# A change to a kernel

A Trainium2 kernel in raw Bass. Each change is traced through the code before it is run; then its result is given, and at the end why.

## The inputs

From the reference program:

~~~python
kernel_name = 'mk_gnn_ffn_d1_gnn_r8_6e23d5'
~~~

The reference program's inputs, by name, type and shape:

~~~text
x: float32 [6250, 256]
src: int32 [100000]
dst: int32 [100000]
edge_attr_256: float32 [100000, 256]
L0_gnn_W1: float32 [512, 256]
L0_gnn_b1: float32 [256]
L0_gnn_W2: float32 [256, 256]
L0_gnn_b2: float32 [256]
L0_gnn_W3: float32 [256, 256]
L0_gnn_b3: float32 [256]
L0_ffn_W_fx: float32 [256, 512]
L0_ffn_b_fx: float32 [512]
L0_ffn_W_x: float32 [256, 512]
L0_ffn_b_x: float32 [512]
L0_ffn_W_slice: float32 [64, 64]
L0_ffn_b_slice: float32 [64]
L0_ffn_W_q: float32 [64, 64]
L0_ffn_W_k: float32 [64, 64]
L0_ffn_W_v: float32 [64, 64]
L0_ffn_W_out: float32 [512, 256]
L0_ffn_b_out: float32 [256]
L0_ffn_temperature: float32 [1, 8, 1, 1]
~~~

## The kernel

This version passes the check below. Parts that the changes do not touch are left out, as marked.

~~~python
from contextlib import ExitStack
import concourse.bass as bass
from concourse import mybir
F32 = mybir.dt.float32
BF16 = mybir.dt.bfloat16
I32 = mybir.dt.int32
ALU = mybir.AluOpType
ACT = mybir.ActivationFunctionType
AX = mybir.AxisListType
P = 128
UNROLL = 4
WINDOW = 64
ROWS_PER_PART = 2
GROUP = P * ROWS_PER_PART
CHUNK_GROUPS = 4
SPLIT = 2
WHOLE = CHUNK_GROUPS - SPLIT
EPS_LN = 1e-5
EPS_NORM = 1e-5
CREDIT = 16
def past(t, n):
    return not isinstance(t, int) or t >= n
def before(t, n):
    return not isinstance(t, int) or t < n
def run_steps(eng, step, total, peel_front, loop_trips):
    first = peel_front * UNROLL
    for t in range(first):
        step(t, t % UNROLL, t // UNROLL)
    with eng.Fori(peel_front, peel_front + loop_trips) as i:
        for s in range(UNROLL):
            step(i * UNROLL + s, s, i)
    for t in range((peel_front + loop_trips) * UNROLL, total):
        step(t, t % UNROLL, t // UNROLL)
def build(nc, x, dst, edges, w1, b1, w2, b2, w3, b3, w_fx, b_fx, w_x, b_x, w_slice, b_slice,
          w_q, w_k, w_v, w_out, b_out, temperature, out):
    N, F = x.shape
    E = edges.shape[0]
    KF = F // P
    H = temperature.shape[1]
    D, G = w_slice.shape
    S = H * G
    PAIRS = S // P
    TILES = -(-N // P)
    NPAD = TILES * P
    LAST_ROWS = N - (TILES - 1) * P
    GROUPS = -(-E // GROUP)
    LAST_EDGES = E - (GROUPS - 1) * GROUP
    LAST_PARTS = LAST_EDGES // ROWS_PER_PART
    CHUNKS = -(-GROUPS // CHUNK_GROUPS)
    CHUNK_EDGES = CHUNK_GROUPS * GROUP
    FULL_CHUNKS = E // CHUNK_EDGES
    TAIL_GROUPS = GROUPS - FULL_CHUNKS * CHUNK_GROUPS
    EDGE_TRIPS = FULL_CHUNKS // UNROLL
    GTILES = -(-GROUPS // P)
    FULL_GTILES = GROUPS // P
    WIDE = 488
    WIDES = -(-(N + WINDOW) // WIDE)
    AGG = WIDE * WIDES
    SCALE = float(D) ** -0.5
    assert F == KF * P and P == 2 * G and D == G and S == 512 and AGG >= N + WINDOW
    assert LAST_EDGES % ROWS_PER_PART == 0 and 2 * EDGE_TRIPS == TILES - 1
    MLP_CHUNKS = (TILES - 1) // 4
    with ExitStack() as ctx:
        def sb(name, shape, dt=F32):
            return ctx.enter_context(nc.sbuf_tensor(name, shape, dt))
        def sem(name):
            return ctx.enter_context(nc.semaphore(name))
        x_sb = sb("x_sb", [P, TILES, F])
# ... lines 69 to 78 left out
        def part(start, size):
            return ring_mem[:, start:start + size]
# ... lines 81 to 109 left out
        SPL = SPLIT * ROWS_PER_PART
        HOT = WHOLE * ROWS_PER_PART
# ... lines 112 to 122 left out
        xn = sb("xn", [P, UNROLL, F])
        xo = xn
        vw = xn[:, :, :]
        ln_t = sb("ln_t", [P, KF, 2 * P])
        w1a_sb = sb("w1a_sb", [P, KF, F])
# ... lines 128 to 150 left out
        bn6 = sb("bn6", [P, UNROLL, 6])
        mv1 = sb("mv1", [P, 2, 2])
        var_e = sb("var_e", [P, UNROLL])
        rstd1 = sb("rstd1", [P, 2])
# ... lines 155 to 168 left out
        ps = ctx.enter_context(nc.psum_tensor("ps", [P, 8, 512], F32))
# ... lines 170 to 192 left out
        bn_done = sem("bn_done")
# ... lines 194 to 196 left out
        xn1_ready = sem("xn1_ready")
        ln_tp = sem("ln_tp")
        ln_t_ready = sem("ln_t_ready")
        h1x_psum = sem("h1x_psum")
        h1x_ready = sem("h1x_ready")
# ... lines 202 to 248 left out
        def upper(v):
            return v.bitcast(BF16)[:, 1::2]
        def tiles_of(t0, n):
            return x_sb[:, bass.ds(t0, n), :]
        @block.sync
        def _(sp):
# ... lines 255 to 264 left out
            sp.dma_start(dst_i[whole:whole + 1, FULL_GTILES, LAST_EDGES:GROUP],
                         row[:, E - (GROUP - LAST_EDGES):E]).then_inc(dst_in, 16)
            def chunk(c, s, i):
                if past(c, UNROLL):
                    sp.wait_ge(sums_ready, c - UNROLL + 1)
                if before(c, FULL_CHUNKS):
                    sp.dma_start(ring[:, s].rearrange("p g k f -> p g (k f)"),
                                 edges[bass.ds(c * CHUNK_EDGES, CHUNK_EDGES), :].rearrange(
                                     "(g p k) f -> p g (k f)", p=P, k=ROWS_PER_PART)).then_inc(edge_in[s], 16)
                else:
                    e0 = FULL_CHUNKS * CHUNK_EDGES
                    e1 = (GROUPS - 1) * GROUP
                    sp.dma_start(ring[:, s, 0:TAIL_GROUPS - 1].rearrange("p g k f -> p g (k f)"),
                                 edges[e0:e1, :].rearrange("(g p k) f -> p g (k f)", p=P,
                                                           k=ROWS_PER_PART)).then_inc(edge_in[s], 16)
                    sp.dma_start(ring[0:LAST_PARTS, s, TAIL_GROUPS - 1].rearrange("p k f -> p (k f)"),
                                 edges[e1:E, :].rearrange("(p k) f -> p (k f)",
                                                          k=ROWS_PER_PART)).then_inc(edge_in[s], 16)
                if s == 0 and before(c, FULL_CHUNKS - 1):
                    if past(c, UNROLL):
                        sp.wait_ge(x_in, i * 16)
                    sp.dma_start(tiles_of(i * 2, 2),
                                 x[bass.ds(i * (2 * P), 2 * P), :].rearrange("(t p) f -> p t f", p=P)
                                 ).then_inc(x_in, 16)
            run_steps(sp, chunk, CHUNKS, 1, EDGE_TRIPS - 1)
            sp.wait_ge(x_clear, 1)
            sp.dma_start(x_sb[0:LAST_ROWS, TILES - 1, :], x[(TILES - 1) * P:N, :]).then_inc(x_tail_in, 16)
            sp.wait_ge(edges_done, 1)
            far = sp.value_load(far_i[0:1, 0:1], min_val=0, max_val=1)
            def reload(g, parts):
                sp.wait_ge(gen_group, g + 1)
                rows = bass.ds(g * GROUP, parts * ROWS_PER_PART)
                sp.dma_start(ring[0:parts, 0, 0].rearrange("p k f -> p (k f)"),
                             edges[rows, :].rearrange("(p k) f -> p (k f)", k=ROWS_PER_PART)).then_inc(gen_e_in, 16)
                sp.dma_start(g_dst[0:parts, :],
                             dst[rows].rearrange("(p k) -> p k", k=ROWS_PER_PART)).then_inc(gen_d_in, 16)
# ... lines 301 to 308 left out
            sp.dma_start(w3_sb, w3.rearrange("(k p) n -> p k n", p=P)).then_inc(w23_in, 16)
            sp.wait_ge(h1x_ready, 2 * (EDGE_TRIPS + 1))
            sp.dma_start(wx, w_x.rearrange("(k p) n -> p k n", p=P)).then_inc(fold_in, 16)
            sp.dma_start(bx_col, b_x.rearrange("(j p) -> p j", p=P), allow_slow_non_contiguous=True).then_inc(fold_in, 16)
# ... lines 313 to 328 left out
            def store(t, s, i):
                if s % 2 == 1:
                    sp.wait_ge(y_ready, t + 1)
                    sp.dma_start(out[bass.ds((t - 1) * P, 2 * P), :].rearrange("(t p) f -> p t f", p=P),
                                 o_sb[:, s - 1:s + 1, :]).then_inc(y_out[s // 2], 16)
                elif isinstance(t, int) and t == TILES - 1:
                    sp.wait_ge(y_ready, TILES)
                    sp.dma_start(out[t * P:N, :], o_sb[0:LAST_ROWS, s, :]).then_inc(y_out[0], 16)
            run_steps(sp, store, TILES, 0, MLP_CHUNKS)
            sp.wait_ge(y_out[0], 16 * (MLP_CHUNKS + 1))
            sp.wait_ge(y_out[1], 16 * MLP_CHUNKS)
        @block.gpsimd
        def _(pool):
# ... lines 342 to 351 left out
            pool.iota(row_no[:, :], [[0, 1]], base=0, channel_multiplier=1,
                      allow_small_or_imprecise_dtypes=True).then_inc(consts, 1)
            pool.memset(agg[:, 1, :], 0.0).then_inc(agg_clear, 1)
            pool.memset(x_sb[:, TILES - 1, :], 0.0).then_inc(x_clear, 1)
            pool.wait_ge(consts, 7)
            def rstd(mv, dest, n, ready, tiles_ready, step_sem, done, count):
                pool.wait_ge(ready, tiles_ready)
                pool.tensor_tensor(var_e[:, 0:n], mv, eps[:, 0:n], ALU.add).then_inc(step_sem, 1)
                pool.wait_ge(step_sem, count)
                pool.tensor_tensor(dest, var_e[:, 0:n], half[:, 0:n], ALU.pow).then_inc(done, 1)
            def ln_pair(i, n):
                rstd(mv1[:, 0:n, 1], rstd1[:, 0:n], n, mv1_ready, i * 2 + n, var1_ready, rstd1_ready, i + 1)
            def low_part(c, b, parts, rows):
                pool.wait_ge(rest_ready, c + 1)
                if past(c, 2):
                    pool.wait_ge(sums_ready, c - 1)
                v = rest[0:parts, b, 0:rows, :].rearrange("p k f -> p (k f)")
                pool.tensor_tensor(low[0:parts, b, 0:rows, :].rearrange("p k f -> p (k f)"), v, upper(v),
                                   ALU.subtract).then_inc(low_ready, 1)
            def chunk(c, s, i):
                if before(c, FULL_CHUNKS - 2):
                    low_part(c + 2, s % 2, P, SPL)
                elif c == FULL_CHUNKS - 2:
                    low_part(c + 2, s % 2, LAST_PARTS, (TAIL_GROUPS - WHOLE) * ROWS_PER_PART)
                if s == 0 and before(c, FULL_CHUNKS - 1):
                    ln_pair(i, 2)
            low_part(0, 0, P, SPL)
            low_part(1, 1, P, SPL)
            run_steps(pool, chunk, CHUNKS, 0, EDGE_TRIPS - 1)
            ln_pair(EDGE_TRIPS, 1)
            pool.wait_ge(h1x_ready, 2 * (EDGE_TRIPS + 1))
            pool.memset(blk_s, 0.0).then_inc(blk_clear, 1)
            pool.wait_ge(edges_done, 2)
            pool.wait_ge(b3_in, 16)
            def add_b3(i, n):
                pool.tensor_tensor(tiles_of(i * 4, n), tiles_of(i * 4, n),
                                   b3_bc.unsqueeze(1).broadcast_to([P, n, F]), ALU.add).then_inc(xb3_ready, 1)
            def rstd_chunk(i, n):
                rstd(mv4[:, 0:n, 1], rstd2[:, bass.ds(i * 4, n)], n, mv2_ready, i * 4 + n, var2_ready,
                     rstd2_ready, i + 1)
            add_b3(0, 4)
            add_b3(1, 4)
            rstd_chunk(0, 4)
            with pool.Fori(1, MLP_CHUNKS - 1) as i:
                add_b3(i + 1, 4)
                pool.wait_ge(rstd2_ready, i)
                rstd_chunk(i, 4)
            add_b3(MLP_CHUNKS, 1)
            pool.wait_ge(rstd2_ready, MLP_CHUNKS - 1)
# ... lines 401 to 405 left out
            def soft_step(t, s, i):
                if past(t, 1) and before(t, TILES + 1):
                    pool.wait_ge(sw_ready, t)
                    pool.wait_ge(sw_summed, t)
                    pool.tensor_tensor(sw_sum, sw_sum, soft[:, (s - 1) % UNROLL, :], ALU.add).then_inc(sw_summed, 1)
                if before(t, TILES):
                    pool.wait_ge(max_ready, t + 1)
                    v = soft[:, s, :].rearrange("p (h g) -> p h g", h=H)
                    pool.tensor_tensor(v, v, mx[:, s, :].unsqueeze(2).broadcast_to([P, H, G]),
                                       ALU.subtract).then_inc(shifted, 1)
            run_steps(pool, soft_step, TILES + 1, 1, (TILES - 1) // UNROLL - 1)
            pool.wait_ge(sw_tp, TILES)
            pool.wait_ge(sw_summed, TILES + 1)
            pool.memset(v_blk, 0.0).then_inc(att_clear, 1)
            pool.memset(a_blk, 0.0).then_inc(att_clear, 1)
            pool.wait_ge(late_in, 16 * 9)
            pool.wait_ge(att_t, 8)
            def residual(t, s, i):
                if past(t, UNROLL):
                    pool.wait_ge(y_ready, t - UNROLL + 1)
                pool.tensor_tensor(xo[:, s, :], x_sb[:, bass.ds(t, 1), :].rearrange("p a f -> p (a f)"),
                                   bout_bc, ALU.add).then_inc(xo_ready, 1)
            run_steps(pool, residual, TILES, 1, MLP_CHUNKS - 1)
        @block.scalar
        def _(act):
            act.dma_start(w1a_sb[:, :, :], w1[0:F, :].rearrange("(k p) n -> p k n", p=P)).then_inc(mlp_in, 16)
            act.dma_start(b1_sb[:, :], b1.rearrange("(m p) -> p m", p=P), allow_slow_non_contiguous=True).then_inc(mlp_in, 16)
            act.dma_start(b2_sb[:, :], b2.rearrange("(m p) -> p m", p=P), allow_slow_non_contiguous=True).then_inc(mlp_in, 16)
            act.wait_ge(mlp_in, 16 * 3)
            def ln_pair(i, n):
                act.wait_ge(ln_tp, i + 1)
                act.activation(ln_t[:, :, 0:n * P], ps[:, 4, :].rearrange("p (k c) -> p k c", k=KF)[:, :, 0:n * P],
                               ACT.Copy).then_inc(ln_t_ready, 1)
                act.wait_ge(h1x_psum, i + 1)
                for m in range(KF):
                    act.activation(h1x[:, m, bass.ds(i * 2 * P, n * P)], ps[:, 5, m * 256:m * 256 + n * P],
                                   ACT.Identity, bias=b1_sb[:, m:m + 1]).then_inc(h1x_ready, 1)
            with act.Fori(0, EDGE_TRIPS) as i:
                ln_pair(i, 2)
            ln_pair(EDGE_TRIPS, 1)
            def relus(i, cols):
                act.wait_ge(h1_sum, i + 1)
                act.activation(h1_t[:, :, 0:cols], h1_t[:, :, 0:cols], ACT.Relu).then_inc(h1_ready, 1)
                act.wait_ge(l2_psum, i + 1)
                for m in range(KF):
                    act.activation(h2_t[:, m, 0:cols], ps[:, 2 + m, 0:cols], ACT.Relu,
                                   bias=b2_sb[:, m:m + 1]).then_inc(h2_ready, 1)
            with act.Fori(0, MLP_CHUNKS) as i:
                relus(i, 4 * P)
            relus(MLP_CHUNKS, P)
            def copy_xn_t(t, b):
                act.wait_ge(tp_ready, t + 1)
                act.activation(xn_t[:, b], ps[:, 2 + b, 0:2 * P].rearrange("p (k n) -> p k n", k=KF),
                               ACT.Copy).then_inc(xn_t_ready, 1)
            def soft_step(t, s, i):
                if past(t, 3):
                    act.wait_ge(sw_tp, t - 2)
                    act.activation(sw_t[:, :, bass.ds((t - 3) * P, P)],
                                   ps[:, 6 + (s - 3) % 2, :].rearrange("p (j n) -> p j n", j=PAIRS),
                                   ACT.Copy).then_inc(sw_t_ready, 1)
                if before(t, TILES - 1):
                    if past(t, 1):
                        act.wait_ge(logits_ready, t)
                    copy_xn_t(t + 1, (s + 1) % 2)
                if before(t, TILES):
                    act.wait_ge(shifted, t + 1)
                    act.activation(soft[:, s, :], soft[:, s, :], ACT.Exp).then_inc(exp_ready, 1)
            copy_xn_t(0, 0)
            run_steps(act, soft_step, TILES + 3, 2, (TILES - 1) // UNROLL - 2)
            act.wait_ge(att_clear, 1)
            act.wait_ge(att_t, 4)
# ... lines 477 to 479 left out
            def stage_step(t, s, i):
                if past(t, UNROLL):
                    act.wait_ge(y_psum, t - UNROLL + 1)
                act.activation(stage[:, s, :].rearrange("p (j n) -> p j n", j=PAIRS),
                               sw_t[:, :, bass.ds(t * P, P)], ACT.Copy).then_inc(staged, 1)
            act.wait_ge(att_t, 8)
            run_steps(act, stage_step, TILES, 1, MLP_CHUNKS - 1)
        @block.vector
        def _(dve):
            done = [0]
            def then(ins):
                ins.then_inc(prep_v, 1)
                done[0] += 1
                return done[0]
# ... lines 494 to 498 left out
            for t in range(GTILES):
                n = then(dve.tensor_scalar(rel_g[:, t, :], dst_f[:, t, :], base_col[:, t:t + 1], None, ALU.subtract))
            dve.wait_ge(prep_v, n)
            dve.wait_ge(prep_v, then(dve.tensor_reduce(far_col[:, :], rel_g, AX.X, ALU.max)))
            then(dve.tensor_reduce(far_one[:, :], far_col[:, :], AX.X, ALU.max))
            dve.wait_ge(prep_t, 1)
            for k in range(ROWS_PER_PART):
                for t in range(GTILES):
                    n = min(P, CHUNKS * CHUNK_GROUPS - t * P)
                    then(dve.tensor_copy(rel[:, t * P:t * P + n, k], ps[:, 6 + k, t * P:t * P + n]))
            dve.wait_ge(prep_t, 2)
            then(dve.tensor_copy(base_i[0:1, :], ps[0:1, 5, :]))
            dve.wait_ge(prep_v, then(dve.tensor_reduce(far_col[0:1, 0:1], ps[0:1, 4, 0:P], AX.X, ALU.max)))
            table = then(dve.tensor_scalar(far_i[0:1, 0:1], far_col[0:1, 0:1], float(WINDOW), None, ALU.is_ge))
            dve.wait_ge(prep_v, table)
            dve.wait_ge(agg_clear, 2)
            dve.wait_ge(consts, 7)
            dve.tensor_scalar(row_ok[:, :], row_no[:, :], float(LAST_ROWS), None, ALU.is_lt).then_inc(groups_added, CREDIT)
            base_regs = [dve.alloc_register(f"base{n}") for n in range(UNROLL * CHUNK_GROUPS)]
            base_of = [None] * len(base_regs)
            def one_hot(dest, c, first, n, done):
                where = rel[:, bass.ds(c * CHUNK_GROUPS + first, n), :].rearrange("p g k -> p (g k)")
                shape = [P, n * ROWS_PER_PART, WINDOW]
                dve.tensor_tensor(dest, iota_w[:, :].unsqueeze(1).broadcast_to(shape),
                                  where.unsqueeze(2).broadcast_to(shape), ALU.is_equal).then_inc(done, 1)
            def hot_whole(c, b):
                one_hot(hot_f[:, b], c, 0, WHOLE, hot_ready)
            def hot_parts(c, b):
                one_hot(hot_b[:, b], c, WHOLE, SPLIT, hot_ready)
            def c_buf(s):
                return s % 2
            def split_rest(c, s, i, parts, rows, loads):
                dve.wait_ge(edge_in[s], i * 16 + loads * 16)
                v = ring[0:parts, s, WHOLE:, :, :].rearrange("p g k f -> p (g k f)")[:, 0:rows * F]
                dve.tensor_tensor(rest[0:parts, c_buf(s), 0:rows, :].rearrange("p k f -> p (k f)"), v, upper(v),
                                  ALU.subtract).then_inc(rest_ready, 1)
            def norm_stats(i, n):
                for a in range(n):
                    dve.bn_stats(bn6[:, a, :], x_sb[:, bass.ds(i * 2 + a, 1), :].rearrange("p a f -> p (a f)")
                                 ).then_inc(bn_done, 1)
                dve.wait_ge(bn_done, i * 2 + n)
                dve.tensor_copy(carrier[:, :], bn6[:, 0, 0:1])
                for a in range(n):
                    dve.bn_aggr(mv1[:, a, :], bn6[:, a, :]).then_inc(mv1_ready, 1)
            def norm_rows(i, n):
                dve.wait_ge(rstd1_ready, i + 1)
                for a in range(n):
                    dve.tensor_scalar(xn[:, a, :], x_sb[:, bass.ds(i * 2 + a, 1), :].rearrange("p a f -> p (a f)"),
                                      mv1[:, a, 0:1], rstd1[:, a:a + 1], ALU.subtract, ALU.mult).then_inc(xn1_ready, 1)
            def chunk(c, s, i):
                if s == 0:
                    dve.load(base_regs, base_i[0:1, bass.ds(i * (UNROLL * CHUNK_GROUPS), UNROLL * CHUNK_GROUPS)])
                    for n, r in enumerate(base_regs):
                        base_of[n] = dve.snap(r, min_val=0, max_val=N)
                dve.wait_ge(sums_ready, c + 1)
                ahead = []
                if before(c, FULL_CHUNKS - 2):
                    trip = i if s < 2 else i + 1
                    ahead.append(lambda: split_rest(c + 2, (s + 2) % UNROLL, trip, P, SPL, 1))
                elif c == FULL_CHUNKS - 2:
                    ahead.append(lambda: split_rest(c + 2, (s + 2) % UNROLL, (c + 2) // UNROLL, LAST_PARTS,
                                                    (TAIL_GROUPS - WHOLE) * ROWS_PER_PART, 2))
                if before(c, CHUNKS - 2):
                    ahead.append(lambda: hot_whole(c + 2, s % 2))
                    ahead.append(lambda: hot_parts(c + 2, s % 2))
                for g in range(CHUNK_GROUPS if before(c, FULL_CHUNKS) else TAIL_GROUPS):
                    dve.wait_ge(groups_added, c * CHUNK_GROUPS + (CREDIT + g))
                    win = agg[:, :, bass.ds(base_of[s * CHUNK_GROUPS + g], WINDOW)]
                    dve.tensor_tensor(win, win, ps[:, s, g * P:(g + 1) * P].rearrange("p (h n) -> p h n", h=KF),
                                      ALU.add).then_inc(groups_added, 1)
                    if ahead:
                        ahead.pop(0)()
                if before(c, FULL_CHUNKS - 1):
                    if s == 0:
                        dve.wait_ge(x_in, i * 16 + 16)
                        norm_stats(i, 2)
                    if s == 1:
                        norm_rows(i, 2)
            for c in range(2):
                hot_whole(c, c)
                split_rest(c, c, 0, P, SPL, 1)
                hot_parts(c, c)
            run_steps(dve, chunk, CHUNKS, 0, EDGE_TRIPS - 1)
            dve.wait_ge(x_tail_in, 16)
            norm_stats(EDGE_TRIPS, 1)
            norm_rows(EDGE_TRIPS, 1)
            dve.wait_ge(groups_added, CREDIT + GROUPS)
            dve.drain().then_inc(edges_done, 1)
            far = dve.value_load(far_i[0:1, 0:1], min_val=0, max_val=1)
            with dve.If(far > 0):
                for n in range(512 // WINDOW):
                    dve.tensor_scalar(g_iota[:, n * WINDOW:(n + 1) * WINDOW], iota_w[:, :], float(n * WINDOW), None,
                                      ALU.add).then_inc(gen_v, 1)
                dve.wait_ge(gen_v, 8)
                dve.drain().then_inc(gen_group, 1)
                PER_GROUP = 3 + WIDES
                def far_group(g, parts):
                    step = g * PER_GROUP + 8
                    dve.wait_ge(gen_d_in, g * 16 + 16)
                    dve.tensor_copy(g_abs[0:parts, :], g_dst[0:parts, :]).then_inc(gen_v, 1)
                    dve.tensor_scalar(g_cov[0:parts, :], rel[0:parts, bass.ds(g, 1), :].rearrange("p g k -> p (g k)"),
                                      float(WINDOW), float(4 * AGG), ALU.is_lt, ALU.mult).then_inc(gen_v, 1)
                    dve.wait_ge(gen_v, step + 2)
                    dve.tensor_tensor(g_abs[0:parts, :], g_abs[0:parts, :], g_cov[0:parts, :], ALU.add).then_inc(gen_v, 1)
                    for w in range(WIDES):
                        dve.wait_ge(gen_v, step + (3 + w))
                        dve.tensor_scalar(g_win[0:parts, :], g_abs[0:parts, :], float(w * WIDE), None,
                                          ALU.subtract).then_inc(gen_v, 1)
                        dve.wait_ge(gen_v, step + (4 + w))
                        for k in range(ROWS_PER_PART):
                            dve.tensor_scalar(g_hot[0:parts, k, :], g_iota[0:parts, :], g_win[0:parts, k:k + 1], None,
                                              ALU.is_equal).then_inc(gen_hot, 1)
                        dve.wait_ge(gen_sums, g * WIDES + (w + 1))
                        view = agg[:, :, w * WIDE:(w + 1) * WIDE]
                        last = dve.tensor_tensor(view, view, ps[:, 0:2, 0:WIDE], ALU.add)
                        last.then_inc(groups_added, 1)
                        dve.wait_ge(groups_added, g * WIDES + (CREDIT + GROUPS + w + 1))
                    dve.memset(g_cov, 0.0).then_inc(gen_group, 1)
# ... lines 617 to 620 left out
            def add_h1(i, cols):
                dve.wait_ge(l1_psum, i + 1)
                dve.tensor_tensor(h1_t[:, :, 0:cols], ps[:, 0:2, 0:cols], h1x[:, :, bass.ds(i * 4 * P, cols)],
                                  ALU.add).then_inc(h1_sum, 1)
            def residual(i, n):
                if past(i, 1):
                    dve.wait_ge(var2_ready, i)
                dve.wait_ge(xb3_ready, i + 1)
# ... lines 629 to 634 left out
                for a in range(n):
                    dve.bn_stats(bn6[:, a, :], x_sb[:, bass.ds(i * 4 + a, 1), :].rearrange("p a f -> p (a f)")
                                 ).then_inc(bn2_done, 1)
                dve.wait_ge(bn2_done, i * 4 + n)
                dve.tensor_copy(carrier[:, :], bn6[:, 0, 0:1])
                for a in range(n):
                    dve.bn_aggr(mv4[:, a, :], bn6[:, a, :]).then_inc(mv2_ready, 1)
                dve.wait_ge(mv2_ready, i * 4 + n)
                dve.tensor_copy(mean2[:, bass.ds(i * 4, n)], mv4[:, 0:n, 0]).then_inc(mean2_ready, 1)
            def heads(v):
                return v.rearrange("p (h g) -> p h g", h=H)
            folded = [0]
            def fold_step(ins):
                ins.then_inc(fold_v, 1)
                folded[0] += 1
                return folded[0]
            dve.wait_ge(h1x_ready, 2 * (EDGE_TRIPS + 1))
            add_h1(0, 4 * P)
            dve.wait_ge(fold_in, 16 * 6)
# ... lines 654 to 666 left out
            for k in range(KF):
                fold_step(dve.tensor_tensor(heads(wc[:, k, :]), heads(ps[:, 6 + k, :]), inv_all, ALU.mult))
            add_h1(MLP_CHUNKS, P)
            residual(MLP_CHUNKS - 1, 4)
            dve.wait_ge(fold_t, 3)
            dve.wait_ge(fold_v, fold_step(dve.tensor_tensor(heads(c_bc), heads(ps[:, 6, :]),
                                                            bsl_bc.unsqueeze(1).broadcast_to([P, H, G]), ALU.add)))
            dve.wait_ge(fold_v, fold_step(dve.tensor_tensor(heads(c_bc), heads(c_bc), inv_all, ALU.mult)))
            residual(MLP_CHUNKS, 1)
            dve.wait_ge(rstd2_ready, MLP_CHUNKS + 1)
            def normalise(t, s):
                if past(t, UNROLL):
                    dve.wait_ge(xn_used, t - UNROLL + 1)
                dve.tensor_scalar(xn[:, s, :], x_sb[:, bass.ds(t, 1), :].rearrange("p a f -> p (a f)"),
                                  mean2[:, bass.ds(t, 1)], rstd2[:, bass.ds(t, 1)], ALU.subtract, ALU.mult
                                  ).then_inc(xn2_ready, 1)
            def soft_step(t, s, i):
                if before(t, TILES - 1):
                    normalise(t + 1, (s + 1) % UNROLL)
                if past(t, 1):
                    r = (s - 1) % UNROLL
                    dve.wait_ge(exp_ready, t)
# ... lines 689 to 691 left out
                    dve.wait_ge(recip_ready, t)
                    if isinstance(t, int) and t == TILES:
                        dve.tensor_scalar(rc[:, r, :], rc[:, r, :], row_ok[:, 0:1], None, ALU.mult).then_inc(recip_ready, 1)
                        dve.wait_ge(recip_ready, t + 1)
                    dve.tensor_tensor(heads(soft[:, r, :]), heads(soft[:, r, :]),
                                      rc[:, r, :].unsqueeze(2).broadcast_to([P, H, G]), ALU.mult).then_inc(sw_ready, 1)
                if before(t, TILES):
                    dve.wait_ge(logits_ready, t + 1)
                    if past(t, UNROLL):
                        dve.wait_ge(sw_tp, t - UNROLL + 1)
                        dve.wait_ge(sw_summed, t - UNROLL + 2)
# ... lines 703 to 706 left out
            normalise(0, 0)
            run_steps(dve, soft_step, TILES + 1, 1, (TILES - 1) // UNROLL - 1)
            n_att = [0]
            def att_step(ins):
                ins.then_inc(att_v, 1)
                n_att[0] += 1
                return n_att[0]
# ... lines 714 to 719 left out
            att_step(dve.tensor_scalar(rnorm, norm, EPS_NORM, None, ALU.add))
            n = att_step(dve.tensor_tensor(nb, bfx_bc, norm.unsqueeze(2).broadcast_to([P, PAIRS, D]), ALU.mult))
            dve.wait_ge(att_v, n)
            n = att_step(dve.reciprocal(rnorm, rnorm))
# ... lines 724 to 728 left out
            dve.wait_ge(att_v, n)
            att_step(dve.tensor_tensor(tok, tok, rnorm.unsqueeze(2).broadcast_to([P, PAIRS, D]), ALU.mult))
            dve.wait_ge(att_t, 3)
            att_step(dve.tensor_copy(tok_t[0:D, :], ps[0:D, 2, :]))
# ... lines 733 to 743 left out
            dve.wait_ge(biased, TILES + 1)
            att_step(dve.tensor_tensor(at3, sp3, att_mx[0:G, :].unsqueeze(2).broadcast_to([G, H, G]), ALU.subtract))
            dve.wait_ge(att_t, 6)
            att_step(dve.tensor_copy(vw, ps[:, 4:6, :].rearrange("p b (j f) -> p (b j) f", f=F)))
# ... lines 748 to 751 left out
            dve.wait_ge(att_v, n)
            att_step(dve.tensor_tensor(at3, at3, att_rc[0:G, :].unsqueeze(2).broadcast_to([G, H, G]), ALU.mult))
            dve.wait_ge(att_t, 7)
            ap = ps[:, 6, 0:PAIRS * G].rearrange("p (j g) -> p j g", j=PAIRS)
# ... lines 756 to 760 left out
            def finish(t, s, i):
                dve.wait_ge(y_psum, t + 1)
                dve.wait_ge(xo_ready, t + 1)
                if past(t, UNROLL):
                    dve.wait_ge(y_out[s // 2], i * 16)
                dve.tensor_tensor(o_sb[:, s, :], ps[:, s, 0:F], xo[:, s, :], ALU.add).then_inc(y_ready, 1)
            run_steps(dve, finish, TILES, 1, MLP_CHUNKS - 1)
        @block.tensor
        def _(pe):
            mm = nc.tensor.matmul
            tr = nc.tensor.transpose
            pe.wait_ge(consts, 7)
# ... lines 773 to 784 left out
            def chunk(c, s, i):
                pe.wait_ge(hot_ready, c * 2 + 2)
                if before(c, FULL_CHUNKS):
                    pe.wait_ge(edge_in[s], i * 16 + 16)
                else:
                    pe.wait_ge(edge_in[s], i * 16 + 32)
                pe.wait_ge(groups_added, c * CHUNK_GROUPS + (CREDIT - (UNROLL - 1) * CHUNK_GROUPS))
                groups = CHUNK_GROUPS if before(c, FULL_CHUNKS) else TAIL_GROUPS
                for g in range(groups):
                    parts = P if before(c, FULL_CHUNKS) or g < groups - 1 else LAST_PARTS
                    if g == WHOLE:
                        pe.wait_ge(low_ready, c + 1)
                    for h in range(KF):
                        cols = slice(h * P, (h + 1) * P)
                        terms = []
                        if g < WHOLE:
                            for k in range(ROWS_PER_PART):
                                terms.append((ring[0:parts, s, g, k, cols],
                                              hot_f[0:parts, s % 2, g * ROWS_PER_PART + k, :]))
                        else:
                            for k in range(ROWS_PER_PART):
                                n = (g - WHOLE) * ROWS_PER_PART + k
                                for v in (upper(ring[0:parts, s, g, k, cols]), upper(rest[0:parts, s % 2, n, cols]),
                                          low[0:parts, s % 2, n, cols]):
                                    terms.append((v, hot_b[0:parts, s % 2, n, :]))
                        for n, (v, hot) in enumerate(terms):
                            last = mm(ps[:, s, g * P + h * WINDOW:g * P + (h + 1) * WINDOW], lhsT=v, rhs=hot,
                                      start=(n == 0), stop=(n == len(terms) - 1))
                last.then_inc(sums_ready, 1)
                if before(c, FULL_CHUNKS - 1):
                    if s == 2:
                        ln_transposes(i, 2)
                    if s == 3:
                        first_layer_x(i, 2)
            def ln_transposes(i, n):
                pe.wait_ge(xn1_ready, i * 2 + n)
                for a in range(n):
                    for k in range(KF):
                        last = tr(ps[:, 4, k * 256 + a * P:k * 256 + (a + 1) * P], xn[:, a, k * P:(k + 1) * P],
                                  ident[:, :])
                last.then_inc(ln_tp, 1)
            def first_layer_x(i, n):
                pe.wait_ge(ln_t_ready, i + 1)
                for m in range(KF):
                    for k in range(KF):
                        last = mm(ps[:, 5, m * 256:m * 256 + n * P], lhsT=w1a_sb[:, k, m * P:(m + 1) * P],
                                  rhs=ln_t[:, k, 0:n * P], start=(k == 0), stop=(k == KF - 1))
                last.then_inc(h1x_psum, 1)
            run_steps(pe, chunk, CHUNKS, 0, EDGE_TRIPS)
            ln_transposes(EDGE_TRIPS, 1)
            first_layer_x(EDGE_TRIPS, 1)
            pe.wait_ge(edges_done, 1)
            far = pe.value_load(far_i[0:1, 0:1], min_val=0, max_val=1)
            def far_group(g, parts):
                pe.wait_ge(gen_e_in, g * 16 + 16)
                for w in range(WIDES):
                    pe.wait_ge(gen_hot, g * (2 * WIDES) + (2 * w + 2))
                    for h in range(KF):
                        for k in range(ROWS_PER_PART):
                            last = mm(ps[:, h, 0:WIDE], lhsT=ring[0:parts, 0, 0, k, h * P:(h + 1) * P],
                                      rhs=g_hot[0:parts, k, 0:WIDE], start=(k == 0), stop=(k == ROWS_PER_PART - 1))
                    last.then_inc(gen_sums, 1)
            with pe.If(far > 0):
                with pe.Fori(0, GROUPS - 1) as g:
                    far_group(g, P)
                far_group(GROUPS - 1, LAST_PARTS)
            pe.wait_ge(edges_done, 2)
            def layer1(i, cols):
                for m in range(KF):
                    for k in range(KF):
                        last = mm(ps[:, m, 0:cols], lhsT=w1b_sb[:, k, m * P:(m + 1) * P],
                                  rhs=agg[:, k, bass.ds(i * 4 * P, cols)], start=(k == 0), stop=(k == KF - 1))
                last.then_inc(l1_psum, 1)
            def layer2(i, cols):
                pe.wait_ge(h1_ready, i + 1)
                for m in range(KF):
                    for k in range(KF):
                        last = mm(ps[:, 2 + m, 0:cols], lhsT=w2_sb[:, k, m * P:(m + 1) * P],
                                  rhs=h1_t[:, k, 0:cols], start=(k == 0), stop=(k == KF - 1))
                last.then_inc(l2_psum, 1)
            def layer3(i, n):
                pe.wait_ge(h2_ready, i * 2 + 2)
                if past(i, 1):
                    pe.wait_ge(x2_ready, i)
                for a in range(n):
                    for k in range(KF):
                        last = mm(ps[:, 4 + a // 2, (a % 2) * F:(a % 2 + 1) * F],
                                  lhsT=h2_t[:, k, a * P:(a + 1) * P], rhs=w3_sb[:, k, :],
                                  start=(k == 0), stop=(k == KF - 1))
                last.then_inc(l3_psum, 1)
# ... lines 875 to 890 left out
            for j in range(PAIRS):
                for k in range(KF):
                    last = mm(ps[:, 6 + k, j * P:(j + 1) * P], lhsT=wx_t[:, k, j, :], rhs=blk_s, start=True, stop=True)
            last.then_inc(fold_t, 1)
            layer2(MLP_CHUNKS - 1, 4 * P)
            layer1(MLP_CHUNKS, P)
            pe.wait_ge(fold_v, 7)
            for j in range(PAIRS):
                last = mm(ps[:, 6, j * P:(j + 1) * P], lhsT=bx_rep[:, j, :], rhs=blk_s, start=True, stop=True)
            last.then_inc(fold_t, 1)
            layer3(MLP_CHUNKS - 1, 4)
            layer2(MLP_CHUNKS, P)
            layer3(MLP_CHUNKS, 1)
            def tp_rows(t, s):
                pe.wait_ge(xn2_ready, t + 1)
                for k in range(KF):
                    last = tr(ps[:, 2 + s % 2, k * P:(k + 1) * P], xn[:, s, k * P:(k + 1) * P], ident[:, :])
                last.then_inc(tp_ready, 1)
            def soft_step(t, s, i):
                r = (s - 3) % UNROLL
                if past(t, 3):
                    pe.wait_ge(sw_ready, t - 2)
                    for k in range(KF):
                        last = mm(ps[:, 4 + k, :], lhsT=xn[:, r, k * P:(k + 1) * P], rhs=soft[:, r, :],
                                  start=isinstance(t, int) and t == 3, stop=isinstance(t, int) and t == TILES + 2)
                    last.then_inc(xn_used, 1)
                if before(t, TILES):
                    pe.wait_ge(xn_t_ready, t + 1)
                    if past(t, 2):
                        pe.wait_ge(biased, t - 1)
                    for k in range(KF):
                        last = mm(ps[:, s % 2, :], lhsT=xn_t[:, s % 2, k, :], rhs=wc[:, k, :],
                                  start=(k == 0), stop=(k == KF - 1))
                    last.then_inc(logits_ready, 1)
                if past(t, 3):
                    if past(t, 5):
                        pe.wait_ge(sw_t_ready, t - 4)
                    for j in range(PAIRS):
                        last = tr(ps[:, 6 + (s - 3) % 2, j * P:(j + 1) * P], soft[:, r, j * P:(j + 1) * P], ident[:, :])
                    last.then_inc(sw_tp, 1)
                if before(t, TILES - 1):
                    tp_rows(t + 1, (s + 1) % UNROLL)
            pe.wait_ge(fold_v, 9)
            tp_rows(0, 0)
            run_steps(pe, soft_step, TILES + 3, 2, (TILES - 1) // UNROLL - 2)
            pe.wait_ge(sw_summed, TILES + 1)
            for j in range(PAIRS):
                last = mm(ps[:, 0, j:j + 1], lhsT=sw_sum[:, j * P:(j + 1) * P], rhs=ones[:, 0:1], start=True, stop=True)
            last.then_inc(att_t, 1)
            pe.wait_ge(att_v, 1)
            pe.wait_ge(late_in, 16 * 9)
            for j in range(PAIRS):
                for k in range(KF):
                    last = mm(ps[:, 1, j * P:(j + 1) * P], lhsT=s_t[:, k, j * P:(j + 1) * P],
                              rhs=wfx_sb[:, k, j * P:(j + 1) * P], start=(k == 0), stop=(k == KF - 1))
            last.then_inc(att_t, 1)
# ... lines 947 to 950 left out
            pe.wait_ge(att_v, 9)
            mm(ps[0:D, 0, :], lhsT=wq_sb[0:D, :], rhs=tok_t[0:D, :], start=True, stop=True)
            mm(ps[0:D, 1, :], lhsT=wk_sb[0:D, :], rhs=tok_t[0:D, :], start=True, stop=True)
            mm(ps[:, 3, :], lhsT=wv2_sb[0:D, :], rhs=tok_t[0:D, :], start=True, stop=True).then_inc(att_t, 1)
            pe.wait_ge(att_a, 1)
            pe.wait_ge(att_v, 10)
            for h in range(H):
                last = mm(ps[0:G, 2, h * G:(h + 1) * G], lhsT=q_t[0:D, h * G:(h + 1) * G],
                          rhs=k_t[0:D, h * G:(h + 1) * G], start=True, stop=True)
            last.then_inc(att_t, 1)
# ... lines 961 to 975 left out
            def project(t, s, i):
                pe.wait_ge(staged, t + 1)
                if past(t, UNROLL):
                    pe.wait_ge(y_ready, t - UNROLL + 1)
                for j in range(PAIRS):
                    last = mm(ps[:, s, 0:F], lhsT=stage[:, s, j * P:(j + 1) * P], rhs=m_blk[:, j, :],
                              start=(j == 0), stop=(j == PAIRS - 1))
                last.then_inc(y_psum, 1)
            run_steps(pe, project, TILES, 1, MLP_CHUNKS - 1)
_INS = ['x', 'dst', 'edge_attr_256', 'L0_gnn_W1', 'L0_gnn_b1', 'L0_gnn_W2', 'L0_gnn_b2', 'L0_gnn_W3', 'L0_gnn_b3',
        'L0_ffn_W_fx', 'L0_ffn_b_fx', 'L0_ffn_W_x', 'L0_ffn_b_x', 'L0_ffn_W_slice', 'L0_ffn_b_slice',
        'L0_ffn_W_q', 'L0_ffn_W_k', 'L0_ffn_W_v', 'L0_ffn_W_out', 'L0_ffn_b_out', 'L0_ffn_temperature']
def kernel(**inputs):
    import numpy as np
    import concourse.bacc as bacc
    from concourse.bass_utils import run_bass_kernel_spmd as run
    nc = bacc.Bacc("TRN2", target_bir_lowering=False, num_devices=1)
    arrays = {f"{n}_in": np.ascontiguousarray(inputs[n]) for n in _INS}
    args = [nc.dram_tensor(n, a.shape, mybir.dt.from_np(a.dtype), kind="ExternalInput").ap()
            for n, a in arrays.items()]
    out = nc.dram_tensor("result", inputs['x'].shape, F32, kind="ExternalOutput").ap()
    build(nc, *args, out)
    return run(nc, [arrays], core_ids=[0]).results[0]["result"]
~~~

## The check

Each version is built for the chip and then run in the instruction-level simulator with its race detector on. The run must end, and the outputs must be finite and agree with the reference within bounds. A version can fail by a data race, a semaphore race, a deadlock, NaN or inf, wrong values, a read of memory that it has not written, or a refusal by the build. The simulator fills memory that was never written with NaN and refuses most reads of bytes that still belong to an earlier tile. The race detector takes semaphore waits and drains, with what follows from them, as order. Queue order serves between TensorE's matmuls and transposes, except in the row-tile case below; on another engine it does not order a compute instruction's write after an earlier compute instruction's read, whatever the distance. It also counts as data races, when nothing orders them, two engines on one PSUM bank and 32-partition quadrant, reads included; two matmuls from different row tiles of one tiling mode into one bank and quadrant; and two Pool instructions in which different Q7 cores both read or both write the same 16 partitions, the cores being counted from each operand's start partition. A wait on an engine's compute instruction covers its earlier compute instructions. Most reads of SBUF or PSUM bytes last written under another tensor's name are refused, padding included.

## Change 1, to the kernel above

~~~diff
--- before.py
+++ after.py
@@ -373,7 +373,7 @@
                     low_part(c + 2, s % 2, P, SPL)
                 elif c == FULL_CHUNKS - 2:
                     low_part(c + 2, s % 2, LAST_PARTS, (TAIL_GROUPS - WHOLE) * ROWS_PER_PART)
-                if s == 0 and before(c, FULL_CHUNKS - 1):
+                if s == 1 and before(c, FULL_CHUNKS - 1):
                     ln_pair(i, 2)
             low_part(0, 0, P, SPL)
             low_part(1, 1, P, SPL)
@@ -436,8 +436,8 @@
                 act.wait_ge(ln_tp, i + 1)
                 act.activation(ln_t[:, :, 0:n * P], ps[:, 4, :].rearrange("p (k c) -> p k c", k=KF)[:, :, 0:n * P],
                                ACT.Copy).then_inc(ln_t_ready, 1)
-                act.wait_ge(h1x_psum, i + 1)
                 for m in range(KF):
+                    act.wait_ge(h1x_psum, i * 2 + (m + 1))
                     act.activation(h1x[:, m, bass.ds(i * 2 * P, n * P)], ps[:, 5, m * 256:m * 256 + n * P],
                                    ACT.Identity, bias=b1_sb[:, m:m + 1]).then_inc(h1x_ready, 1)
             with act.Fori(0, EDGE_TRIPS) as i:
@@ -532,19 +532,18 @@
                 v = ring[0:parts, s, WHOLE:, :, :].rearrange("p g k f -> p (g k f)")[:, 0:rows * F]
                 dve.tensor_tensor(rest[0:parts, c_buf(s), 0:rows, :].rearrange("p k f -> p (k f)"), v, upper(v),
                                   ALU.subtract).then_inc(rest_ready, 1)
-            def norm_stats(i, n):
-                for a in range(n):
-                    dve.bn_stats(bn6[:, a, :], x_sb[:, bass.ds(i * 2 + a, 1), :].rearrange("p a f -> p (a f)")
-                                 ).then_inc(bn_done, 1)
+            def norm_stats(i, a):
+                dve.bn_stats(bn6[:, a, :], x_sb[:, bass.ds(i * 2 + a, 1), :].rearrange("p a f -> p (a f)")
+                             ).then_inc(bn_done, 1)
+            def norm_sums(i, n):
                 dve.wait_ge(bn_done, i * 2 + n)
                 dve.tensor_copy(carrier[:, :], bn6[:, 0, 0:1])
                 for a in range(n):
                     dve.bn_aggr(mv1[:, a, :], bn6[:, a, :]).then_inc(mv1_ready, 1)
-            def norm_rows(i, n):
+            def norm_rows(i, a):
                 dve.wait_ge(rstd1_ready, i + 1)
-                for a in range(n):
-                    dve.tensor_scalar(xn[:, a, :], x_sb[:, bass.ds(i * 2 + a, 1), :].rearrange("p a f -> p (a f)"),
-                                      mv1[:, a, 0:1], rstd1[:, a:a + 1], ALU.subtract, ALU.mult).then_inc(xn1_ready, 1)
+                dve.tensor_scalar(xn[:, a, :], x_sb[:, bass.ds(i * 2 + a, 1), :].rearrange("p a f -> p (a f)"),
+                                  mv1[:, a, 0:1], rstd1[:, a:a + 1], ALU.subtract, ALU.mult).then_inc(xn1_ready, 1)
             def chunk(c, s, i):
                 if s == 0:
                     dve.load(base_regs, base_i[0:1, bass.ds(i * (UNROLL * CHUNK_GROUPS), UNROLL * CHUNK_GROUPS)])
@@ -571,17 +570,21 @@
                 if before(c, FULL_CHUNKS - 1):
                     if s == 0:
                         dve.wait_ge(x_in, i * 16 + 16)
-                        norm_stats(i, 2)
+                    if s < 2:
+                        norm_stats(i, s)
                     if s == 1:
-                        norm_rows(i, 2)
+                        norm_sums(i, 2)
+                    if s >= 2:
+                        norm_rows(i, s - 2)
             for c in range(2):
                 hot_whole(c, c)
                 split_rest(c, c, 0, P, SPL, 1)
                 hot_parts(c, c)
             run_steps(dve, chunk, CHUNKS, 0, EDGE_TRIPS - 1)
             dve.wait_ge(x_tail_in, 16)
-            norm_stats(EDGE_TRIPS, 1)
-            norm_rows(EDGE_TRIPS, 1)
+            norm_stats(EDGE_TRIPS, 0)
+            norm_sums(EDGE_TRIPS, 1)
+            norm_rows(EDGE_TRIPS, 0)
             dve.wait_ge(groups_added, CREDIT + GROUPS)
             dve.drain().then_inc(edges_done, 1)
             far = dve.value_load(far_i[0:1, 0:1], min_val=0, max_val=1)
@@ -811,11 +814,11 @@
                             last = mm(ps[:, s, g * P + h * WINDOW:g * P + (h + 1) * WINDOW], lhsT=v, rhs=hot,
                                       start=(n == 0), stop=(n == len(terms) - 1))
                 last.then_inc(sums_ready, 1)
-                if before(c, FULL_CHUNKS - 1):
-                    if s == 2:
-                        ln_transposes(i, 2)
-                    if s == 3:
-                        first_layer_x(i, 2)
+                if past(c, UNROLL):
+                    if s == 0:
+                        ln_transposes(i - 1, 2)
+                    if s == 1 or s == 2:
+                        first_layer_x(i - 1, 2, s - 1)
             def ln_transposes(i, n):
                 pe.wait_ge(xn1_ready, i * 2 + n)
                 for a in range(n):
@@ -823,16 +826,21 @@
                         last = tr(ps[:, 4, k * 256 + a * P:k * 256 + (a + 1) * P], xn[:, a, k * P:(k + 1) * P],
                                   ident[:, :])
                 last.then_inc(ln_tp, 1)
-            def first_layer_x(i, n):
-                pe.wait_ge(ln_t_ready, i + 1)
-                for m in range(KF):
-                    for k in range(KF):
-                        last = mm(ps[:, 5, m * 256:m * 256 + n * P], lhsT=w1a_sb[:, k, m * P:(m + 1) * P],
-                                  rhs=ln_t[:, k, 0:n * P], start=(k == 0), stop=(k == KF - 1))
+            def first_layer_x(i, n, m):
+                if m == 0:
+                    pe.wait_ge(ln_t_ready, i + 1)
+                else:
+                    pe.wait_ge(h1x_ready, i * 2 + 1)
+                for k in range(KF):
+                    last = mm(ps[:, 5, m * 256:m * 256 + n * P], lhsT=w1a_sb[:, k, m * P:(m + 1) * P],
+                              rhs=ln_t[:, k, 0:n * P], start=(k == 0), stop=(k == KF - 1))
                 last.then_inc(h1x_psum, 1)
-            run_steps(pe, chunk, CHUNKS, 0, EDGE_TRIPS)
+            run_steps(pe, chunk, CHUNKS, 1, EDGE_TRIPS - 1)
+            first_layer_x(EDGE_TRIPS - 1, 2, 0)
+            first_layer_x(EDGE_TRIPS - 1, 2, 1)
             ln_transposes(EDGE_TRIPS, 1)
-            first_layer_x(EDGE_TRIPS, 1)
+            for m in range(KF):
+                first_layer_x(EDGE_TRIPS, 1, m)
             pe.wait_ge(edges_done, 1)
             far = pe.value_load(far_i[0:1, 0:1], min_val=0, max_val=1)
             def far_group(g, parts):
~~~

### Trace

1. The diff, in order.
   - Pool: `ln_pair(i, 2)` moves from s == 0 to s == 1 (`mv1_ready`, `rstd1_ready`).
   - Scalar: one `h1x_psum` wait per i becomes one per m, at `i * 2 + (m + 1)`; bank 5 is read.
   - Vector: `norm_stats` handles one tile, `norm_sums` is separate, and `norm_rows` handles one tile (`bn6`, `mv1`, `xn`, `bn_done`, `xn1_ready`).
   - Vector chunk: stats at s 0 and 1, sums at s 1, rows at s 2 and 3. The tail uses the new calls.
   - Tensor chunk: transposes of pair i-1 at s 0, first layer m=0 at s 1 and m=1 at s 2, guarded by `past(c, UNROLL)`.
   - `first_layer_x` takes m, waits on `ln_t_ready` or `h1x_ready`, and increments `h1x_psum` per m.
   - Tensor loop: peel 1, `EDGE_TRIPS - 1` trips, then explicit calls after it.

2. Sizes come first. Write T for `EDGE_TRIPS`. `FULL_CHUNKS` is 4T to 4T+3. In the old code a static s == 0 step at c = 4T must not pass `before(c, FULL_CHUNKS - 1)`, since the tail already does pair T with its one tile. So FULL_CHUNKS is 4T or 4T+1. The tail chunk is really used: `split_rest(... (TAIL_GROUPS - WHOLE) ...)` needs rows, so CHUNKS is FULL_CHUNKS + 1, which is 4T+1 or 4T+2. The `- 1` in the old guard excludes something only when FULL_CHUNKS is 4T+1; then the guard is exactly c < 4T. That is the likely size, and both are followed.

3. Pool: can `ln_pair` at s == 1 stall the chain? For i = 0, `low_part(3, 1, ...)` waits `rest_ready >= 4`. Vector's chunk 1 issues that `split_rest` among its `ahead` items, before `norm_sums`. Pool then waits `mv1_ready >= 2`, given by the two `bn_aggr`. Vector needs `rstd1_ready >= 1` only at s == 2. Pool's loop covers i = 0..T-2 and its static part reaches c = 4T-3, below the guard in either size. No cycle.

4. Vector's `bn6` and `mv1`: is a read followed by an unordered overwrite? `norm_rows(i, 1)` reads `mv1[:, 1, 0]` at c = 4i+3. `norm_sums(i+1)` rewrites it at c = 4i+5. Between them chunk 4i+4 does `dve.wait_ge(groups_added, c * CHUNK_GROUPS + (CREDIT + g))` with g = 1, which needs that chunk's g = 0 add and so covers the earlier Vector reads. The stats of tile 0 have the same cover from the chunks after s == 1. `norm_sums` waits `bn_done >= 2i+2`, covering both stats. The x tile is covered too: `x_in` is waited at s == 0, and s == 1 reads the same DMA's second tile.

5. `xn` overwrite. Tensor issues `sums_ready` 4i+5, then the transposes of pair i, then chunk 4i+5. Vector writes `xn[:, 0]` for pair i+1 at c = 4i+6, after `sums_ready >= 4i+7`. Matmuls complete in program order, as the Trainium skill's TensorE page states, so that wait covers the transposes. In the 4T+2 case the tail row write follows `sums_ready >= 4T+2`, past the transposes of pair T-1 at c = 4T. Ordered.

6. Regular first layer, pair 0. At c = 4, `tr` writes bank 4 after `xn1_ready >= 2`. Scalar copies bank 4 to `ln_t`, giving `ln_t_ready` 1. At c = 5, m=0 writes bank 5 columns 0..255 and `h1x_psum` becomes 1. Scalar reads it and gives `h1x_ready` 1. At c = 6, m=1 waits `h1x_ready >= 0 * 2 + 1`, writes columns 256..511, and `h1x_psum` becomes 2. Scalar's m=1 read waits for 2. The next m=0 waits `ln_t_ready >= 2`, which Scalar gives after both reads. Bank 5 is thus handed over cleanly, and the rewrite of `ln_t` comes after `h1x_psum` 2.

7. End of Tensor's chunks with CHUNKS = 4T+2. The Fori covers i = 1..T-1, so pairs 0..T-2 are complete and `h1x_psum` is 2T-2. Static c = 4T has s = 0: `ln_transposes(T-1, 2)`. Static c = 4T+1 has s = 1 and passes `past(c, UNROLL)`: `first_layer_x(T-1, 2, 0)`, `h1x_psum` 2T-1. Then the code continues with:
   `first_layer_x(EDGE_TRIPS - 1, 2, 0)`
   `first_layer_x(EDGE_TRIPS - 1, 2, 1)`
   The first of these repeats m=0. Its only wait is `ln_t_ready >= T`, already met by the first copy.

8. Is the repeated write ordered with Scalar's read? Scalar waits `h1x_psum >= (T-1) * 2 + 1`, which the first m=0 meets, then reads `ps[:, 5, 0:256]`. The repeat writes the same columns of bank 5 with no wait on `h1x_ready`. Nothing orders that read with the write, on any schedule. The Trainium skill's PSUM page calls two engines at once in one bank and quadrant a collision, not an arbitrated access. The repeat also takes `h1x_psum` to 2T, so Scalar's m=1 read of columns 256..511 no longer waits for the true m=1 product; that matmul waits only `h1x_ready >= 2T-1`, so a second unordered pair arises in bank 5.

9. Does a hang come before it? Every remaining target is met or exceeded: the extra increment only makes Scalar's waits pass early, and the `h1x_ready` and `ln_t_ready` targets are reachable. No deadlock in this size.

10. The other size, FULL_CHUNKS = 4T, CHUNKS = 4T+1. There the explicit m=0 is not a repeat. But Vector's s == 3 step at c = 4T-1 fails `before(c, 4T - 1)`, so `norm_rows(T-1, 1)` is skipped. `xn1_ready` ends at 2T, while `ln_transposes(EDGE_TRIPS, 1)` waits for 2T+1: a hang. So neither size is sound.

11. The engines and operands of the split instructions are unchanged in kind: Vector and Pool work on SBUF here, Scalar reads PSUM. Nothing new for the build to refuse. The left-out parts of `residual` and `soft_step` do not decide this.

12. Weighing. The old guard points to FULL_CHUNKS = 4T+1, where the tail step s == 1 and the explicit call both issue m=0 of pair T-1, leaving Tensor's write of bank 5 unordered with Scalar's read. That is certain on every schedule and precedes any comparison of values. The hang belongs to the less likely size. The forecast is a data race.

Verdict before the run: it fails with a data race (chance of passing: 3 in 100).

### Result

The version failed with a data race.

~~~text
PsumBankConflict: PSUM bank conflict (core 0): Activation READ(ps) and the earlier PE WRITE(ps) both use PSUM bank 5, partitions 0-31, and nothing orders them: the earlier instruction is PE instruction #3328 and engine Activation is only synchronized with PE instructions through #3327.
Prior Instruction I-2588 :  PE Matmult wait:S[ln_t_ready]>=24 out=[dt.float32@ps_set+2560:[[4096, 128], [1, 256]]] in=[dt.float32@ln_t_set:[[512, 128], [1, 256]], dt.float32@w1a_sb_set:[[512, 128], [1, 128]]] start_tensor_calc=True stop_tensor_calc=False tile_size=(128, 128) tile_position=(0, 0) 
Current Instruction I-524 : ACT Activation out=[dt.float32@big_set:R[Activation_tmp_522][[25232, 128], [1, 256]]] in=[dt.float32@ps_set+2560:[[4096, 128], [1, 256]], dt.float32@b1_sb_set:[[2, 128], [1, 1]], 1, 0] func=ActivationFunctionType.Identity  update:S[h1x_ready]++1
~~~

## Trying a fix

Steps 7 and 8 found this: PE #3328, waiting `ln_t_ready` >= 24, is the repeated m=0 of pair 23, writing bank 5; the Activation read is ordered only through #3327. A repair must issue that product once, so the explicit m=0 call goes and m=1 stays.

~~~diff
--- before.py
+++ after.py
@@ -837,5 +837,4 @@
                 last.then_inc(h1x_psum, 1)
             run_steps(pe, chunk, CHUNKS, 1, EDGE_TRIPS - 1)
-            first_layer_x(EDGE_TRIPS - 1, 2, 0)
             first_layer_x(EDGE_TRIPS - 1, 2, 1)
             ln_transposes(EDGE_TRIPS, 1)
~~~

With T = 24, `h1x_psum` reaches 47 at the last chunk, 48 at the explicit m=1, then 49 and 50 for the tail tile, exactly Scalar's targets. Each of these bank 5 writes then follows the read before it through `h1x_ready` or `ln_t_ready`. `xn1_ready` still reaches 2T+1. The remaining risk is a fault the first one hid, such as memory shared in a left-out line; the printed waits show none, so a pass is likely. Chance of passing: 91 in 100.

The patched version passed the check.

The pass confirms that the fault is gone and that no hang or wrong value lay behind it; the patched version was not run on a chip. The patch cures the fault: the surplus matmuls and their increment are gone, and no order is added. It gives up nothing of the change, since the m=0 product of pair 23 is still issued at the static step.

## Why change 1 failed

The deciding rule is in the check and on the Trainium skill's PSUM page: two engines on one bank and quadrant need an order between them.

Before the change, `run_steps(pe, chunk, CHUNKS, 0, EDGE_TRIPS)` issued both halves of each pair once inside the loop. Each pair's `ln_t_ready` wait came after Scalar's reads of the previous pair.

A chip could be harmed too: by the PSUM page, colliding reads mostly return wrong data. The surplus increment can also release Scalar's m=1 read before that product is complete (not run separately).

The trace in hindsight. The forecast was right. Step 7 decided it, by finding m=0 of pair T-1 issued both at the static s == 1 step and by the explicit call; step 8 traced the unordered read. Step 2 left two sizes open and leaned on the old guard. The message gives T = 24, and the repeat it reports fits the 4T+2 case: 98 chunks, with c = 97 as the last. That settles step 10: its hang needs 97 chunks, and the patched version does not have it. The second unordered pair of step 8, Scalar's m=1 read against the m=1 matmul, follows from the code but was not reported. It goes with the surplus increment, so the patched version lacks it.

To carry over. When work is shifted one loop iteration later, list which shifted pieces the static remainder steps already issue before adding the explicit calls after the loop. A repeated piece can bring both an unguarded write and a surplus semaphore increment.
